# A change to a kernel

A Trainium2 kernel in raw Bass for eight cores. Each change is traced through the code before it is run; then its result is given, and at the end why.

## The inputs

From the reference program:

~~~python
kernel_name = 'mk_seq_postln_d1_jaxref_1024_e2bbf3'
def setup_inputs(seed: int = 0):
    np.random.seed(seed)
    _w = jnp.asarray
    def _L0_attn_setup():
        import jax, jax.numpy as jnp
        import numpy as np
        B, T, E, H = (1, 2048, 1024, 16)
        HD = E // H
        key = jax.random.key(seed)
        ks = jax.random.split(key, 8)
        s = 0.02
        mk = lambda k, sh: jax.random.normal(k, sh, jnp.float32) * s
        return {'x': jax.random.normal(ks[0], (B, T, E), jnp.float32), 'wq': mk(ks[1], (E, E)), 'bq': jnp.zeros((E,), jnp.float32), 'wk': mk(ks[2], (E, E)), 'bk': jnp.zeros((E,), jnp.float32), 'wv': mk(ks[3], (E, E)), 'bv': jnp.zeros((E,), jnp.float32), 'wg': mk(ks[4], (E, E)), 'bg': jnp.zeros((E,), jnp.float32), 'wo': mk(ks[5], (E, E)), 'bo': jnp.zeros((E,), jnp.float32), 'wd': mk(ks[6], (H, E)), 'bd': jnp.zeros((H,), jnp.float32), 'gamma': jnp.ones((E,), jnp.float32), 'beta': jnp.zeros((E,), jnp.float32)}
    _L0_attn_in = _L0_attn_setup()
    def _L0_ffn_setup():
        import jax, jax.numpy as jnp
        import numpy as np
        B, K, D = (128, 32, 1024)
        E = 32
        H = int(D * 0.25)
        def _rsqrt_uniform(key, shape, d):
            bound = d ** (-0.5)
            return jax.random.uniform(key, shape, jnp.float32, -bound, bound)
        key = jax.random.key(seed)
        ks = jax.random.split(key, 7)
        return {'x': jax.random.normal(ks[0], (B, K, D), jnp.float32), 'router_w': _rsqrt_uniform(ks[1], (E, D), D), 'router_b': _rsqrt_uniform(ks[2], (E,), D), 'weights1': _rsqrt_uniform(ks[3], (E, D, H), H), 'bias1': _rsqrt_uniform(ks[4], (E, H), H), 'weights2': _rsqrt_uniform(ks[5], (E, H, D), D), 'bias2': _rsqrt_uniform(ks[6], (E, D), D)}
    _L0_ffn_in = _L0_ffn_setup()
    _d = {
        "L0_attn_x": _L0_attn_in["x"],
        "L0_attn_wq": _L0_attn_in["wq"],
        "L0_attn_bq": _L0_attn_in["bq"],
        "L0_attn_wk": _L0_attn_in["wk"],
        "L0_attn_bk": _L0_attn_in["bk"],
        "L0_attn_wv": _L0_attn_in["wv"],
        "L0_attn_bv": _L0_attn_in["bv"],
        "L0_attn_wg": _L0_attn_in["wg"],
        "L0_attn_bg": _L0_attn_in["bg"],
        "L0_attn_wo": _L0_attn_in["wo"],
        "L0_attn_bo": _L0_attn_in["bo"],
        "L0_attn_wd": _L0_attn_in["wd"],
        "L0_attn_bd": _L0_attn_in["bd"],
        "L0_attn_gamma": _L0_attn_in["gamma"],
        "L0_attn_beta": _L0_attn_in["beta"],
        "L0_ffn_router_w": _L0_ffn_in["router_w"],
        "L0_ffn_router_b": _L0_ffn_in["router_b"],
        "L0_ffn_weights1": _L0_ffn_in["weights1"],
        "L0_ffn_bias1": _L0_ffn_in["bias1"],
        "L0_ffn_weights2": _L0_ffn_in["weights2"],
        "L0_ffn_bias2": _L0_ffn_in["bias2"],
    }
    _x0 = _d["L0_attn_x"]
    _d["L0_attn_x"] = jax.random.normal(jax.random.fold_in(jax.random.key(seed), 1), (8, 4096, 1024), dtype=_x0.dtype)
    del _x0
    return _d
~~~

## The kernel

This version passes the check below. Parts that the changes do not touch are left out, as marked.

~~~python
import math
import numpy as np
import concourse.bass as bass
import concourse.mybir as mybir
from concourse.bass_utils import run_bass_kernel_spmd
from concourse.bass import IndirectOffsetOnAxis
F32 = mybir.dt.float32
BF16 = mybir.dt.bfloat16
AF = mybir.ActivationFunctionType
ALU = mybir.AluOpType
AXX = mybir.AxisListType.X
D = 1024
H = 16
HD = 64
NE = 32
HF = 256
# ... lines 17 to 23 stand in the diff
NOID = 65536
class Plan:
    def __init__(self, npair=8, nqt=8):
        self.tiles, self.entries, self.segs = [], [], []
        for p in range(npair):
            for qt in range(nqt):
                c = qt // 4
                n0 = len(self.tiles)
                far = list(range(16, 32)) if c == 0 else []
                full = list(range(4 * qt + 4, 16 * (c + 1)))
                diag = [4 * qt + i for i in (3, 2, 1, 0)]
                low = list(range(4 * qt))
                for kt in far + full + diag + low:
                    self.tiles.append((p, qt, kt))
                d0 = n0 + len(far) + len(full)
                if far:
                    self._seg(p, qt, 2, [(n0 + i, 0, 512) for i in range(len(far))])
                self._seg(p, qt, 1, [(n0 + len(far) + i, 0, 512) for i in range(len(full))]
                          + [(d0 + 3 - i, 0, 128 * i) for i in (3, 2, 1)])
                self._seg(p, qt, 0, [(d0 + 3 - i, 128 * i, 512) for i in range(4)]
                          + [(d0 + 4 + i, 0, 512) for i in range(len(low))])
        self.nt = len(self.tiles)
        self.per = per = self.nt // npair
        self._groups(npair)
        self.work, self.turns_at, self.seg_at, self.sel_at = [], [], [], []
        self.seg_it = {}
        self.turn, self.order = {}, []
        for key in self.groups[-1]:
            self._turn(key)
        todo = [(key, c) for i in range(npair) for key in self.groups[i]
                for c in range(self.chunks(key))]
        cost = [0]
        for (key, c) in todo:
            cost.append(cost[-1] + self.COST[key[0]])
        bound = [0]
        for i in range(npair):
            bound.append(bound[-1] + sum(self.COST[key[0]] * self.chunks(key)
                                         for key in self.groups[i]))
        e, it, u, closed, owed = 0, 0, 0, -10, None
        sent, open_, ends, sel_of = 0, False, [], []
        self.norm_at = []
        while (e < len(self.entries) or owed or u < len(ends) or sent < len(todo)
               or not self.norm_at):
            items, turns, seg, sel = [], [], [], []
            pi = min(it // per, npair - 1)
            want = bound[pi] + min(bound[pi + 1] - bound[pi],
                                   max(0, it - pi * per - 2) * (bound[pi + 1] - bound[pi])
                                   // (per - 24))
            back = want - cost[sent]
            last_u = nqt * (npair - 1) - 1
            if not self.norm_at and len(sel_of) > last_u and it >= sel_of[last_u] + 10:
                while open_:
                    sent, open_ = self._chunk(todo, sent, items, turns)
                self._turn(("N", 0, 0))
                items.append(("ck", (("N", 0, 0), 0)))
                turns.append(("N", 0, 0))
                self.norm_at.append(it)
            elif u < len(ends) and it >= ends[u] + 3:
                while open_:
                    sent, open_ = self._chunk(todo, sent, items, turns)
                self._turn(("s", u))
                items.append(("sel", u))
                sel.append(u)
                sel_of.append(it)
                turns.append(("s", u))
                u += 1
                while (sent < len(todo) and cost[sent] < want and len(items) < 3
                       and self._ready(todo[sent], turns)):
                    sent, open_ = self._chunk(todo, sent, items, turns)
            elif owed:
                items.append(("rows", owed))
                sg = self.entries[owed[0]][4]
                if owed[1] - 1 == self.segs[sg]["last"]:
                    closed = it
                    self.seg_it[sg] = it
                    seg.append(sg)
                    if self.segs[sg]["kind"] == 0:
                        ends.append(it)
                owed = None
            else:
# ... lines 104 to 268 left out
def build_program(T=4096, detect_races=True):
# ... lines 270 to 308 left out
    def sb(name, shape, dt):
        return es.enter_context(nc.sbuf_tensor(name, shape, dt))
    MEMN = 103936
    mem = sb("mem", [128, MEMN], BF16)
# ... lines 313 to 334 left out
    def sem(name):
        return es.enter_context(nc.semaphore(name))
    nc.const_aps.register(F32, -5.0 * LN2C, cb["cSc"][:, 0:1])
    nc.const_aps.register(F32, 1e-5, cb["cSc"][:, 1:2])
    NPR = H // 2
# ... lines 340 to 351 left out
    wot = qkv[:, 0, 0:2 * T].rearrange("p (a b) -> p a b", a=8)
    ogb = qkv[:, 0, 2 * T:4 * T].rearrange("p (i s q) -> p i s q", i=4, s=2)
    og = xT
# ... lines 355 to 460 left out
    s_ogm = sem("og_gated")
# ... lines 462 to 477 left out
    NIT = 4 * (NPR - 1)
    OG_AT = {N0 + 6 + j * ((NT - N0 - 8) // NIT): j for j in range(NIT)}
# ... lines 480 to 494 left out
    def divide(e, u):
        p, qt = divmod(u, 8)
        e.wait_ge(s_rc, 4 * u + 4)
        if u >= U7:
            dst = og[:, NPR - 1, 512 * qt:512 * (qt + 1)]
# ... lines 500 to 544 left out
    def gated(e, j):
        c, q0 = j // 4, 1024 * (j % 4)
        dst = og[:, c, q0:q0 + 1024]
        own = j < NIT
# ... lines 549 to 553 left out
        if j == NIT:
# ... lines 555 to 558 left out
        e.tensor_tensor(dst, o, ogb[:, j % 4, 1, :], ALU.mult).then_inc(s_ogm, 1)
# ... lines 560 to 575 left out
    with nc.Block("blkF") as blk:
# ... lines 577 to 661 left out
        def _(e):
# ... lines 663 to 687 left out
            for key in plan.order:
# ... lines 689 to 709 left out
                elif key == ("N", 0, 0):
# ... lines 711 to 716 left out
                    for j in range(NIT + 4):
                        c, q0 = j // 4, 1024 * (j % 4)
                        if j >= 4:
                            e.wait_ge(s_ogm, j - 3)
                        if j < NIT:
# ... lines 722 to 943 left out
        def _(e):
# ... lines 945 to 961 left out
            def consume(key):
# ... lines 963 to 965 left out
                if kind == "O":
                    e.wait_ge(s_grp, k + 1)
                    e.wait_ge(s_sp, 48 * (NPR - 1))
                    e.tensor_copy(wot[:, :, 128 * tb:128 * (tb + 1)],
# ... lines 970 to 1185 left out
    WB = ([wsp[:, i, :, :] for i in (2, 3)]
          + [og[:, :, 512 * k:512 * (k + 1)] for k in range(NTB)]
# ... lines 1188 to 1195 left out
    pz = [esC.enter_context(nc.psum_tensor(f"pz{i}", [128, 1024], F32)) for i in range(2)]
# ... lines 1197 to 1214 left out
    s_tid = sem("token_ids_written")
# ... lines 1216 to 1256 left out
            e.wait_ge(s_s1, 2 * (n - NXB) + 2)
            e.wait_ge(s_idc, n - NXB + 1)
        e.dma_start(out=xsr[:, n % NXB, :, :],
                    in_=sc["xs"][SPE * n:SPE * (n + 1), :].rearrange("(b p) d -> p b d", p=128)
                    ).then_inc(s_xsl[n % NXB], 16)
    cvx = Carver(mem[:, x0:x0 + NTC * RP], NTC * RP)
    sx = cvx.take([128, 8, 512], F32)
    kx = cvx.take([128, T], BF16)
    vx = cvx.take([128, NKT, 128], BF16)
    px = cvx.take([128, T], BF16)
    ptx = cvx.take([128, NKT, 128], BF16)
    qx = cvx.take([128, 128], BF16)
    ox = cvx.take([128, 128], BF16)
    tx = cvx.take([128, 512], F32)
    qn = cvx.take([128, 8], F32)
    mx = cvx.take([128, 4], F32)
    lx = cvx.take([128, 2, 16], F32)
    gx = kx
    g_free = sem("g_tile_free")
    g_ld = sem("g_rows_landed")
    g_wf = sem("g_weights_free")
    g_lw = sem("g_weights_landed")
    g_t = sem("g_transposed")
    g_te = sem("g_evacuated")
    g_w1 = sem("g_w1_done")
    g_h = sem("g_relu")
    g_w2 = sem("g_w2_done")
    g_s1 = sem("g_summed")
    g_sq = sem("g_squared")
    g_v = sem("g_variance")
    g_sd = sem("g_deviation")
    g_rs = sem("g_factors")
    g_nm = sem("g_normalised")
    g_os = sem("g_scattered")
    g_v1 = sem("g_dve_step")
    m_kv = g_lw
    m_q = g_ld
    m_s = g_w1
    m_sr = g_sq
    m_mx = g_s1
    m_e = g_h
    m_p = g_v
    m_t = g_t
    m_te = g_te
    m_o = g_w2
    m_or = g_free
    m_os = g_os
    m_nv = g_sd
    m_nr = g_rs
    m_gl = g_wf
    m_gd = g_nm
    m_v = g_v1
    m_pl = sem("m_o_landed")
    m_n = sem("m_norm_or_gates_made")
    m_np = sem("m_norm_product")
    m_ok = sem("m_factors_made")
    s_fl = sem("sums_checked")
    s_fp = sem("checks_added")
    s_flag = sem("flag_made")
    def take(e, sm, n):
        e.wait_ge(sm, n)
        e.sem_inc(sm, -n)
    def max_sync(e):
        with e.Fori(0, NPR) as p:
            e.dma_start(out=kx[:, :], in_=sc["kd"][bass.ds(p * 128, 128), :]).then_inc(m_kv, 16)
            e.dma_start(out=vx[:, :, :], in_=sc["vd"][bass.ds(p * 128, 128), :]
                        .rearrange("p (k d) -> p k d", d=128)).then_inc(m_kv, 16)
            with e.Fori(0, NKT) as i:
                e.dma_start(out=qx[:, :], in_=sc["qd"][bass.ds(p * T + i * 128, 128), :]
                            ).then_inc(m_q, 16)
                take(e, m_or, 2)
                e.dma_start(out=sc["om"][bass.ds(p * T + i * 128, 128), :], in_=ox[:, :]
                            ).then_inc(m_os, 16)
                take(e, m_os, 16)
        e.dma_start(out=og[:, :, :].rearrange("r p (k c) -> r (p k) c", c=128),
                    in_=sc["om"][:, :].rearrange("(k r) c -> r k c", r=128)).then_inc(m_pl, 16)
        for p in range(NPR - 1):
            if p == 0:
                take(e, m_ok, 1)
            else:
                take(e, m_gd, 1)
            e.dma_start(out=gx[:, :], in_=sc["gt"][128 * p:128 * (p + 1), :]).then_inc(m_gl, 16)
    def max_tensor(e, project):
        with e.Fori(0, NPR) as p:
            take(e, m_kv, 32)
            with e.Fori(0, NKT) as i:
                take(e, m_q, 16)
                for h in range(2):
                    hr = slice(64 * h, 64 * h + 64)
                    for r in range(2):
                        if r:
                            take(e, m_sr, 1)
                        for c in range(4):
                            k0 = 512 * (4 * r + c)
                            mm = e.matmul(pz[c // 2][:, 512 * (c % 2):512 * (c % 2 + 1)],
                                          qx[hr, :], kx[hr, k0:k0 + 512], start=True, stop=True,
                                          tile_position=(64 * h, 0))
                        mm.then_inc(m_s, 1)
                    take(e, m_p, 1)
                    for r in range(2):
                        if r:
                            take(e, m_te, 1)
                        for j in range(16):
                            kt = 16 * r + j
                            mm = e.transpose(pt[j // 8][:, 128 * (j % 8):128 * (j % 8 + 1)],
                                             px[:, 128 * kt:128 * (kt + 1)], cb["cIdent"][:, :])
                        mm.then_inc(m_t, 1)
                    take(e, m_te, 1)
                    for kt in range(NKT):
                        mm = e.matmul(ph[0][hr, 0:128], vx[:, kt, hr], ptx[:, kt, :],
                                      start=(kt == 0), stop=(kt == NKT - 1),
                                      tile_position=(0, 64 * h))
                    mm.then_inc(m_o, 1)
        take(e, m_n, 1)
        e.matmul(ph[0][:, 0:2 * NPR], cb["cBlk"][:, :], gnr[:, :, :], start=True, stop=True
                 ).then_inc(m_np, 1)
        take(e, m_n, 1)
        for t in range(2):
            project(t, 0, NPR - 1)
    def max_scalar(e):
        with e.Fori(0, NPR) as p:
            with e.Fori(0, NKT) as i:
                for h in range(2):
                    take(e, m_mx, 1)
                    e.activation(out=px[:, :], in_=sx[:, :, :].rearrange("p c k -> p (c k)"),
                                 func=AF.Exp, bias=mx[:, 1:2], scale=1.0, accum_out=mx[:, 2:3]
                                 ).then_inc(m_e, 1)
        take(e, m_nv, 1)
        e.activation(out=gnl[:, :], in_=gnv[:, :], func=AF.Ln, bias=1e-5, scale=1.0
                     ).then_inc(m_nr, 1)
        take(e, m_nr, 1)
        e.activation(out=gnl[:, :], in_=gnl[:, :], func=AF.Exp, scale=-0.5).then_inc(m_nr, 2)
    def max_vector(e):
        def own(inst):
            inst.then_inc(m_v, 1)
            take(e, m_v, 1)
        own(e.memset(gsum[:, :, :], 0.0))
        own(e.memset(gsq[:, :, :], 0.0))
        own(e.tensor_copy(lx[:, 0, :], ldB[:, :]))
        with e.Fori(0, NPR) as p:
            for c in range(8):
                own(e.tensor_scalar(qn[:, c:c + 1], cb["cPCM"][:, 0:1], -1.0, 512.0 * c,
                                    ALU.mult, ALU.add))
            with e.Fori(0, NKT) as i:
                for h in range(2):
                    hr = slice(64 * h, 64 * h + 64)
                    for c in range(8):
                        own(e.tensor_scalar(tx[:, :], cj5[:, :], qn[:, c:c + 1], 0.0, ALU.add,
                                            ALU.max))
                        if c % 4 == 0:
                            take(e, m_s, 1)
                        own(e.scalar_tensor_tensor(sx[:, c, :], tx[:, :], lx[:, 0, h:h + 1],
                                                   pz[c % 4 // 2][:, 512 * (c % 2):512 * (c % 2 + 1)],
                                                   ALU.mult, ALU.add))
                        if c == 3:
                            e.sem_inc(m_sr, 1)
                    own(e.tensor_reduce(mx[:, 0:1], sx[:, :, :].rearrange("p c k -> p (c k)"), AXX,
                                        ALU.max))
                    e.tensor_scalar(mx[:, 1:2], mx[:, 0:1], -1.0, None, ALU.mult).then_inc(m_mx, 1)
                    take(e, m_e, 1)
                    own(e.reciprocal(mx[:, 3:4], mx[:, 2:3]))
                    e.tensor_scalar(px[:, :], px[:, :], mx[:, 3:4], None, ALU.mult).then_inc(m_p, 1)
                    for r in range(2):
                        take(e, m_t, 1)
                        for j in range(2):
                            own(e.tensor_copy(ptx[:, 16 * r + 8 * j:16 * r + 8 * j + 8, :],
                                              pt[j][:, :].rearrange("p (a b) -> p a b", a=8)))
                        e.sem_inc(m_te, 1)
                    take(e, m_o, 1)
                    e.tensor_copy(ox[hr, :], ph[0][hr, 0:128]).then_inc(m_or, 1)
                own(e.tensor_scalar(qn[:, :], qn[:, :], -128.0, None, ALU.add))
            own(e.tensor_copy(lx[:, 1, 0:14], lx[:, 0, 2:16]))
            own(e.tensor_copy(lx[:, 0, 0:14], lx[:, 1, 0:14]))
        take(e, m_pl, 16)
        for p in range(NPR):
            own(e.tensor_reduce(gsum[:, p, 0:1], og[:, p, :], AXX, ALU.add))
            own(e.scalar_tensor_tensor(px[:, :], og[:, p, :], 1.0, og[:, p, :], ALU.mult, ALU.mult,
                                       accum_out=gsq[:, p, 0:1]))
        bv = pp["bv"][:, :]
        own(e.tensor_reduce(gnt[:, 0, :], gsum[:, :, :], AXX, ALU.add))
        own(e.tensor_reduce(gnt[:, 1, :], gsq[:, :, :], AXX, ALU.add))
        own(e.scalar_tensor_tensor(gnr[:, 0, :], bv, float(T), gnt[:, 0, :], ALU.mult, ALU.add))
        own(e.tensor_tensor(gnt[:, 0, :], gnt[:, 0, :], gnr[:, 0, :], ALU.add))
        own(e.tensor_tensor(gnt[:, 0, :], gnt[:, 0, :], bv, ALU.mult))
        e.tensor_tensor(gnr[:, 1, :], gnt[:, 0, :], gnt[:, 1, :], ALU.add).then_inc(m_n, 1)
        take(e, m_np, 1)
        own(e.tensor_copy(gnm[:, :, :], ph[0][:, 0:2 * NPR].rearrange("p (s c) -> p s c", s=2)))
        own(e.tensor_tensor(gnt[:, 0, :], gnm[:, 0, :], gnm[:, 0, :], ALU.mult))
        e.tensor_tensor(gnv[:, :], gnm[:, 1, :], gnt[:, 0, :], ALU.subtract).then_inc(m_nv, 1)
        take(e, m_nr, 2)
        own(e.tensor_tensor(gnsc[:, :], pp["gamma"][:, :], gnl[:, :], ALU.mult))
        own(e.tensor_tensor(gnt[:, 0, :], bv, gnm[:, 0, :], ALU.subtract))
        own(e.tensor_tensor(gnt[:, 0, :], gnt[:, 0, :], gnsc[:, :], ALU.mult))
        own(e.tensor_tensor(gnbi[:, :], gnt[:, 0, :], pp["beta"][:, :], ALU.add))
        e.sem_inc(m_ok, 1)
        for p in range(NPR - 1):
            own(e.tensor_scalar(og[:, p, :], og[:, p, :], gnsc[:, p:p + 1], gnbi[:, p:p + 1],
                                ALU.mult, ALU.add))
            take(e, m_gl, 16)
            own(e.tensor_tensor(og[:, p, :], og[:, p, :], gx[:, :], ALU.mult))
            e.sem_inc(m_gd if p < NPR - 2 else m_n, 1)
    with nc.Block("blkT") as blk:
        @blk.sync
        def _(e):
            e.wait_ge(s_on, UNITS)
            e.wait_ge(s_flag, 1)
            with e.If(e.value_load(flg[0:1, 0:1]) > 0):
                max_sync(e)
            for t in range(NTC):
                if t >= 4:
                    e.wait_ge(s_res, t - 3)
                e.dma_start(out=xr[:, t % 4, :], in_=sc["x"][128 * t:128 * (t + 1), :]
                            ).then_inc(s_xr[t % 4], 16)
                if t == 3:
                    e.wait_ge(s_ogm, NIT + 4)
                    load_w(e, 0)
                    load_w(e, 1)
                if t % 4 == 3 and t >= 7:
                    load_w(e, 2 + (t - 7) // 4)
            e.wait_ge(s_scat, 16 * NTC)
            for n in range(3):
                load_x(e, n)
            for n in range(NTB + 1, NWB):
                load_w(e, n)
            for n in range(NE):
                if n + 3 < NE:
                    load_x(e, n + 3)
                if n + NWB < NE:
                    load_w(e, n + NWB)
            for i in range(4):
                e.wait_ge(s_xr[i], 16 * (NTC // 4))
            for i in range(4):
                e.wait_ge(s_os[i], 16 * (2 * NE // 4))
        @blk.gpsimd
        def _(e):
            last_row = e.alloc_register("last_row")
            e.reg_mov(last_row, T - 1)
            e.tensor_copy(x2id, cb["cPCM"][:, :].rearrange("p (t o) -> p t o", o=1)
                          ).then_inc(s_tid, 1)
            e.wait_ge(s_tid, 1)
            for b, (t0, t1) in enumerate(BAT):
                e.wait_ge(s_rd, RD0[b + 1])
                for t in range(t0, t1):
                    e.indirect_dma_start(sc["xs"][:, :],
                                         IndirectOffsetOnAxis(idxall[:, t:t + 1], 0),
                                         x2v[:, t, :], None).then_inc(s_scat, 16)
            for m in range(NE):
                for b in range(2):
                    k = 2 * m + b
                    e.wait_ge(s_nm, k + 1)
                    e.wait_ge(s_idc, m + 1)
                    e.indirect_dma_start(out[:, :],
                                         IndirectOffsetOnAxis(ids[:, 2 * (m % NXB) + b:2 * (m % NXB) + b + 1], 0),
                                         oout[:, k % 4, :], None, bounds_check=last_row,
                                         oob_is_err=False).then_inc(s_os[k % 4], 16)
            for i in range(4):
                e.wait_ge(s_os[i], 16 * (2 * NE // 4))
        @blk.tensor
        def _(e):
            def project(t, c0, c1):
                if t >= 2 and c0 == 0:
                    e.wait_ge(s_res, t - 1)
                if t % 8 == 0 and c1 == 8:
                    e.wait_ge(s_ogm, NIT + t // 8 + 1)
                for c in range(c0, c1):
                    for nh in range(2):
                        e.matmul(pz[t % 2][:, 512 * nh:512 * (nh + 1)],
                                 og[:, c, 128 * t:128 * (t + 1)],
                                 wot[:, c, 512 * nh:512 * (nh + 1)], start=(c == 0), stop=False)
                if c1 == 8:
                    for nh in range(2):
                        mm = e.matmul(pz[t % 2][:, 512 * nh:512 * (nh + 1)],
                                      cb["cIdent"][:, NE:NE + 1].broadcast_to([128, 128]),
                                      bias[:, 512 * nh:512 * (nh + 1)], start=False, stop=True)
                    mm.then_inc(s_op, 1)
            def x2_transposes(t):
                e.wait_ge(s_x2, t + 1)
                if t >= 2:
                    e.wait_ge(s_x2e, t - 1)
                for dc in range(8):
                    mm = e.transpose(pt[t % 2][:, 128 * dc:128 * (dc + 1)],
                                     x2v[:, t, 128 * dc:128 * (dc + 1)], cb["cIdent"][:, :])
                mm.then_inc(s_x2t, 1)
            def logits(t):
                b = [t0 <= t < t1 for (t0, t1) in BAT].index(True)
                if t == 0:
                    e.wait_ge(s_rw, 128)
                if t == BAT[b][0] and b >= 2:
                    e.wait_ge(s_rd, RD0[b - 1])
                e.wait_ge(s_x2e, t + 1)
                i = t - BAT[b][0]
                dst = ph[b % 2][:, 32 * i:32 * (i + 1)]
                for dc in range(8):
                    e.matmul(dst, xt2[:, t % 2, dc, :], rwt[:, dc, :], start=(dc == 0), stop=False)
                e.matmul(dst, cb["cIdent"][:, NE + 1:NE + 2].broadcast_to([128, 128]),
                         bias[:, 0:NE], start=False, stop=True).then_inc(s_lgt, 1)
            def ranks(b):
                t0, t1 = BAT[b]
                dst = ph[b % 2][:, 256:256 + 32 * (t1 - t0)]
                e.wait_ge(s_rd, RD0[b] + 5 + t1 - t0)
                e.matmul(dst, cb["cLTs"][:, :], msk[:, t0:t1, :], start=True, stop=False)
                e.matmul(dst, cb["cOnesB"][:, :], run[:, t0:t1, :], start=False, stop=True
                         ).then_inc(s_rank, 1)
            def xst_group(n, g):
                i = 2 * n + g
                if i >= 2:
                    e.wait_ge(s_xse, i - 1)
                for dc in range(8):
                    mm = e.transpose(pt[g][:, 128 * dc:128 * (dc + 1)],
                                     xsr[:, n % NXB, g, 128 * dc:128 * (dc + 1)],
                                     cb["cIdent"][:, :])
                mm.then_inc(s_xst, 1)
            def second(m):
                e.wait_ge(s_h, 2 * m + 2)
                e.wait_ge(s_w2l[m % NWB], 16 * (m // NWB + 1))
                for b in range(2):
                    if m >= 1:
                        e.wait_ge(s_s1, 2 * (m - 1) + b + 1)
                    for kc in range(2):
                        for nh in range(2):
                            e.matmul(pz[b][:, 512 * nh:512 * (nh + 1)],
                                     hts[:, m % 2, 256 * kc + 128 * b:256 * kc + 128 * (b + 1)],
                                     w2v(m)[:, 2 * kc + nh, :],
                                     start=(kc == 0), stop=False)
                    for nh in range(2):
                        mm = e.matmul(pz[b][:, 512 * nh:512 * (nh + 1)],
                                      cb["cIdent"][:, m:m + 1].broadcast_to([128, 128]),
                                      bias[:, 512 * nh:512 * (nh + 1)],
# ... lines 1585 to 1618 left out
            e.matmul(pz[0][:, 0:NE], cb["cOnesB"][:, :], run[:, 32, :],
# ... lines 1620 to 1718 left out
        def _(e):
            def residual(t):
# ... lines 1721 to 1724 left out
                e.scalar_tensor_tensor(sln[:, t % 3, :], pz[t % 2][:, :], 1.0, xr[:, t % 4, :],
# ... lines 1726 to 1812 left out
            def summed(m, b):
# ... lines 1814 to 1817 left out
                e.scalar_tensor_tensor(s1t[:, k % 4, :], pz[b][:, :], 0.0,
# ... lines 1819 to 1830 left out
            e.tensor_scalar(f[:, 2:3], f[:, 0:1], LMIN, None, ALU.is_ge).then_inc(s_fl, 1)
            e.tensor_scalar(f[:, 3:4], f[:, 1:2], LMAX, None, ALU.is_le).then_inc(s_fl, 1)
# ... lines 1833 to 1843 left out
            for j in range(NIT, NIT + 4):
# ... lines 1845 to 1873 left out
            e.tensor_reduce(rt_c[:, :], pz[0][:, 0:NE], AXX, ALU.max).then_inc(s_rd, 1)
# ... lines 1875 to 1926 left out
    with nc.Block("blkG") as blk:
# ... lines 1928 to 1953 left out
        def _(e):
            over = e.value_load(cnt_i[0:1, 0:1])
            with e.If(over > SPE):
                with e.Fori(0, T // 128) as i:
# ... lines 1958 to 1965 left out
                    with e.Fori(0, NE) as n:
# ... lines 1967 to 1976 left out
                        for nh in range(2):
                            for kc in range(2):
                                e.matmul(pz[0][:, 512 * nh:512 * (nh + 1)],
                                         hg[:, 128 * kc:128 * (kc + 1)],
                                         w2v(0)[:, 2 * kc + nh, :],
                                         start=(kc == 0), stop=False)
                            mm = e.matmul(pz[0][:, 512 * nh:512 * (nh + 1)],
                                          cb["cOnesB"][0:1, :],
                                          b2g[0:1, 512 * nh:512 * (nh + 1)],
# ... lines 1986 to 2012 left out
        def _(e):
# ... lines 2014 to 2017 left out
            with e.If(over > SPE):
                with e.Fori(0, T // 128) as i:
# ... lines 2020 to 2027 left out
                    with e.Fori(0, NE) as n:
# ... lines 2029 to 2035 left out
                        e.tensor_scalar(gtmp, pz[0][:, :], 0.0, gm, ALU.max, ALU.mult
# ... lines 2037 to 2116 left out
~~~

## The check

Each version is built for the chip and then run in the instruction-level simulator with its race detector on. The run must end, and the outputs must be finite and agree with the reference within bounds. A version can fail by a data race, a semaphore race, a deadlock, NaN or inf, wrong values, a read of memory that it has not written, or a refusal by the build. The simulator fills memory that was never written with NaN and refuses most reads of bytes that still belong to an earlier tile.

## Change 1, to the kernel above

~~~diff
--- before.py
+++ after.py
@@ -17,7 +17,7 @@
 NCORES = 8
 LN2C = float(math.log(2.0))
 NP = 10
-LMIN, LMAX = 1.0, 1e30
+LMIN, LMAX = 1e9, 1e30
 PPB = ("bq", "bk", "bv", "bg", "gamma", "beta")
 SPE = 256
 RP = 1028
~~~

### Trace

1. The diff has one hunk. `LMIN, LMAX = 1.0, 1e30` becomes `1e9, 1e30`. The printed user of LMIN is `e.tensor_scalar(f[:, 2:3], f[:, 0:1], LMIN, None, ALU.is_ge)`. No buffer, bank, semaphore or shape is altered directly.

2. Which way does the flag go now? f column 0 is tested against a floor and column 1 against a ceiling, so they look like the smallest and largest softmax sums. The making of f and flg is left out. Inputs are standard normal with weights of 0.02, so q and k have deviation about 0.64 and scores q.k/8 about 0.4. A sum over at most 4096 keys is thousands at most, and 1e9 is far above it. `value_load(flg[0:1, 0:1]) > 0` should now hold on every core, and `max_sync`, `max_tensor`, `max_scalar` and `max_vector` run for the first time.

3. Does the fallback handshake close? For p=0, i=0, h=0, sync loads kx and vx (m_kv 32) and qx (m_q 16). Tensor writes four 512-wide products into pz[0] and pz[1] and raises m_s to 1. Vector takes it at c=0, finishes c=3, and raises m_sr. Tensor takes that and writes the second half; vector takes m_s at c=4. Each count returns to 0 before its next increment.

4. The middle: vector raises m_mx, scalar writes px and raises m_e, vector scales px and raises m_p. Tensor transposes kt 0..15 into pt[0] and pt[1], m_t=1; vector evacuates, m_te=1; the same for 16..31. Then 32 matmuls fill ph[0][hr, 0:128], m_o=1. Vector copies ox and raises m_or, which reaches 2 after h=1. Head 1 writes partitions 64..127 while head 0's copy read 0..63: different quadrants, so no bank conflict.

5. Is qx, ox or kx reused too early? Sync takes m_or 2 before the store, takes m_os 16 after it, and only then loads the next qx. At i=31 the same chain precedes the next kx and vx. At p=7, i=31 it precedes the load of `sc["om"]` into og. Rows p*T+i*128+d land at og[d, p, 128*i+c], which is right.

6. Normalisation tail: m_n 1, m_np 1, m_n again after p=6. m_gd is raised for p=0..5 (six) and taken for p=1..6 (six). m_nr goes 1, 0, 2, 0. `project(t, 0, NPR - 1)` starts again at c=0 with start=True, so old sums in pz are discarded. No deadlock is seen.

7. Where does the scratch live? `cvx = Carver(mem[:, x0:x0 + NTC * RP], NTC * RP)`. The takes in bf16 columns are sx 8192, kx 4096, vx 4096, px 4096, ptx 4096, qx 128, ox 128, tx 1024, qn 16, mx 8, lx 64: 25944 against 32*1028 = 32896. It fits. The region has 32 rows of 1028 columns, exactly one row per token tile, which is the layout of x2v: 1024 values and 4 further columns sent by `x2v[:, t, :]` to `sc["xs"]`.

8. Who else writes those bytes in blkT? gpsimd begins with `e.tensor_copy(x2id, cb["cPCM"]...).then_inc(s_tid, 1)`, with no wait on s_flag or any m_ semaphore. x2id has shape [128, 32, 1], one id for each tile row, in the row tails of x2v. The carving of x2v and x2id is left out; size and use point to x0. Tails at columns 1024..1027 fall in sx, those near 9248 in kx, and so on.

9. Does a line order the two? Sync waits only s_on and s_flag before writing kx. Vector's printed fallback waits only m_ semaphores before writing sx. The printed wait on s_tid is gpsimd's own. So the pool copy and the kx DMA or sx writes touch the same bytes unordered. Without the fallback nobody writes the scratch, which explains why the version before passes. Even if the copy is early, the ids would be overwritten and no fallback line writes them again, so the output would be wrong.

10. Weighing: the handshake closes, while the token-id write at block start collides with scratch over the x2 region. The race is met before wrong ids can reach the output. The main doubt is the unseen carving of x2id. The forecast is a data race.

Verdict before the run: it fails with a data race (chance of passing: 27 in 100).

### Result

The version failed with a data race.

~~~text
RaceCondition: Single-core race (core 0)
WRITE(mem) without proper synchronization with prior op WRITE(mem) which is Pool instruction #583, but this WRITE is only synchronized with Pool instructions through #582. The current op is SDMA packets on HWDGE queue of SP (qSPDynamicHW) engines 0,1,2,3,4,5,6,7,8,9,10,11,12,13,14,15 (#349 on engine 0).
Prior Instruction I-31253 :  PL TensorCopy out=[dt.uint32@mem_set+25088:[[51968, 128], [514, 32]]] in=[dt.float32@cPCM_s_set:[[32, 128], [1, 32]]]  update:S[token_ids_written]++1
Current Instruction I-30937 :  SP DMACopy out=[dt.bfloat16@mem_set+57344:[[103936, 128], [1, 4096]], R64[SP_bcreg0_lo:SP_bcreg0_hi]] in=[dt.bfloat16@k_sc_set:R[SP_tmp_30935][[4096, 128], [1, 4096]], R64[SP_bcreg0_lo:SP_bcreg0_hi]] queue=qSPDynamicHW mode=Copy oob_is_err=True cce_op=AluOpType.bypass single_packet=False ant_dge_precooked=True  update:S[g_weights_landed]+=16
~~~

## Why change 1 failed

Another version passed the same check. Against the failing version:

~~~diff
--- before.py
+++ after.py
@@ -1337,6 +1337,10 @@
                 take(e, m_gd, 1)
             e.dma_start(out=gx[:, :], in_=sc["gt"][128 * p:128 * (p + 1), :]).then_inc(m_gl, 16)
     def max_tensor(e, project):
+        for t in range(2):
+            for nh in range(2):
+                e.matmul(pz[t][:, 512 * nh:512 * (nh + 1)], og[:, 0, 128 * t:128 * (t + 1)],
+                         wot[:, 0, 512 * nh:512 * (nh + 1)], start=False, stop=True)
         with e.Fori(0, NPR) as p:
             take(e, m_kv, 32)
             with e.Fori(0, NKT) as i:
@@ -1491,6 +1495,7 @@
         def _(e):
             last_row = e.alloc_register("last_row")
             e.reg_mov(last_row, T - 1)
+            e.wait_ge(s_ogm, NIT + 4)
             e.tensor_copy(x2id, cb["cPCM"][:, :].rearrange("p (t o) -> p t o", o=1)
                           ).then_inc(s_tid, 1)
             e.wait_ge(s_tid, 1)
~~~

The message pairs Pool #583, the copy into `x2id`, with the SP DMA into `kx`.

In bf16 columns the DMA starts at 57344. `kx` follows 8192 columns of `sx`, so x0 = 49152. The copy starts at uint32 25088, which is column 50176 = x0 + 1024, and steps 514 words = 1028 columns. Row tails 7 to 10 (x0 + 8220, 9248, 10276, 11304) lie inside `kx`.

`LMIN` = 1e9 makes the flag true, so `max_sync` runs. In this block SP has waited only for `s_on` and `s_flag`, and the message says that its DMA is ordered with Pool only through #582. Pool starts the copy with no wait. In the earlier kernel the same lines stood, and the untaken `If` kept the DMA from running.

Hunk 1 adds four products into `pz` with no wait and no increment, so it orders neither Pool nor SP. Hunk 2 removes the race: `e.wait_ge(s_ogm, NIT + 4)` needs the four last gated products, which likely follow `max_vector` (its call is left out), hence all scratch use. That is a cure, since the ids are written after the scratch is dead. `LMIN` is not restored, so the repaired version still takes the fallback.

The deciding rule, that overlapping writes issued by different engines need proper synchronization, comes from the message; the Trainium skill's overview likewise calls unsynchronised access to one memory a real hazard. A chip would be harmed (not run): an early copy loses ids to the scratch, and a late one can corrupt scratch in use.

The trace in hindsight. The forecast was right and for the right cause. Steps 8 and 9 decided it: the Pool copy with no wait, against the `kx` DMA and `sx` writes. Recounted: 25944 of 32896 columns, six `m_gd` increments and six takes, tail 9248 inside `kx`; all hold.

Step 3 is false in "Each count returns to 0 before its next increment": `m_kv`, which it includes, goes 16 then 32 before tensor takes 32. This harms nothing.

Steps 2, 8 and 10 rested on left-out lines, for the flag's making and the carving of `x2id`. The result settles both: the fallback DMA ran, and its addresses overlap the id column as supposed. The later passing version, which keeps the fallback taken, supports the closed handshake of steps 3 to 6.

To carry over. When a changed constant turns on a branch that never ran before, list the memory its scratch shares and check every other engine's early writes there for a wait that orders them with the branch.
